# A change to a kernel

A Trainium2 kernel in raw Bass. Each change is traced through the code before it is run; then its result is given, and at the end why.

## The inputs

From the reference program:

~~~python
kernel_name = 'mk_gps_d1_gnn_r8_305a37'
~~~

The reference program's inputs, by name, type and shape:

~~~text
x: float32 [12500, 256]
src: int32 [200000]
dst: int32 [200000]
L0_gnn_weight: float32 [256, 256]
L0_gnn_attn_l: float32 [4, 64]
L0_gnn_attn_r: float32 [4, 64]
L0_mix_Wq: float32 [256, 256]
L0_mix_Wk: float32 [256, 256]
L0_mix_Wv: float32 [256, 256]
L0_mix_Wm: float32 [256, 256]
L0_mix_W1: float32 [512, 512]
L0_mix_W2: float32 [512, 256]
L0_mix_g1: float32 [256]
L0_mix_b1: float32 [256]
L0_mix_g2: float32 [256]
L0_mix_b2: float32 [256]
L0_ffn_sW1: float32 [256, 256]
L0_ffn_sb1: float32 [256]
L0_ffn_sW2: float32 [256, 128]
L0_ffn_sb2: float32 [128]
L0_ffn_sW3: float32 [128, 256]
L0_ffn_sb3: float32 [256]
L0_ffn_eW1: float32 [4, 256, 128]
L0_ffn_eb1: float32 [4, 128]
L0_ffn_eW2: float32 [4, 128, 64]
L0_ffn_eb2: float32 [4, 64]
L0_ffn_eW3: float32 [4, 64, 256]
L0_ffn_eb3: float32 [4, 256]
L0_ffn_gW: float32 [256, 4]
L0_ffn_gb: float32 [4]
~~~

## The kernel

This version passes the check below. Parts that the changes do not touch are left out, as marked.

~~~python
import math
from contextlib import ExitStack
import concourse.bass as bass
from concourse import mybir
F32 = mybir.dt.float32
F32R = mybir.dt.float32r
I32 = mybir.dt.int32
ALU = mybir.AluOpType
ACT = mybir.ActivationFunctionType
AXX = mybir.AxisListType.X
N_NODES = 12500
C = 256
HEADS, HEAD_CH = 4, 64
MIX_HEADS, MIX_CH = 8, 32
EXPERTS, TOPK = 4, 2
LN_EPS, ATT_EPS = 1e-5, 1e-6
P = 128
R = 128
T = 4
GR = R * T
NG = -(-N_NODES // GR)
LAST_T = 2
LAST_R = (N_NODES - (NG - 1) * GR) // LAST_T
LAST_AT = (NG - 1) * GR
CK = C // P
BANK = 512
LINE, HALF_LINE = 64, 32
MOVING, HELD = 0, 1
XT_W = C + HEADS
XA_W = XT_W + HEADS
KX_W = C + 2
XA_PITCH = KX_PITCH = 288
QUAD = 32
PARTS = (0, 8, 16)
E1_BANKS, Q_BANK, MT2_BANK = (4, 6, 7, 1), 2, 2
LAST_E1, LAST_OUT, S2_BANK = (6, 2, 3, 4), (6, 7, 2, 3), 7
END_E1, END_OUT, END_LOGITS, END_LOGITS_AT = (1, 5, 3, 6), (0, 1), 4, 2 * P
W_AT, W_TOTAL = {}, 0
for _name, _chunks, _cols in (("Wq", 2, 256), ("W1", 4, 512), ("W2", 4, 256), ("sW1", 2, 256), ("sW2", 2, 128),
                              ("sW3", 1, 256), ("eW1", 8, 128), ("eW3", 2, 256)):
    W_AT[_name] = (W_TOTAL, _cols)
    W_TOTAL += _chunks * _cols
SEMAPHORES = (
    "base", "den", "den_rows", "dx", "e1_mm", "e1_relu", "e2_hi", "e2_lo", "e2_mm", "e2_relu", "e2g",
    "g_hi", "g_split", "gate_rows", "gates", "gath0", "gath1", "gb", "gnn", "gw", "h_lo", "h_mm", "h_relu", "hb_mm", "ident", "lg", "lg_mm", "lt_mm",
    "idx0", "idx1", "k_exp", "kden", "k_hi", "k_mm", "k_split", "kf", "kvT", "kv_mm", "kx", "kxT", "kxs", "kxt_mm", "mT",
    "mT_hi", "m_mm", "m_norm", "masks", "mt", "mv_m", "mv_x1", "mv_y", "mv_z", "out", "out_mm", "p1_act",
# ... lines 48 to 54 stand in the diff
def gps_layer(nc, A):
    ctx = ExitStack()
    with ctx:
        used = [0]
        def sb(name, shape, dt=F32, stack=ctx, side=None):
            lines = -(-4 * math.prod(shape[1:]) // LINE)
            if side is not None and used[0] % 2 != side:
                stack.enter_context(nc.sbuf_tensor(name + "_side", [P, LINE // 4], F32))
                used[0] += 1
            made = stack.enter_context(nc.sbuf_tensor(name, shape, dt))
            if -(-4 * math.prod(shape[1:]) // HALF_LINE) % 2:
                stack.enter_context(nc.sbuf_tensor(name + "_fill", [P, HALF_LINE // 4], F32))
            used[0] += lines
            return made
        S = {name: ctx.enter_context(nc.semaphore("s_" + name)) for name in SEMAPHORES}
        def tiles(g):
            return LAST_T if isinstance(g, int) and g == NG - 1 else T
        def nodes(g):
            return LAST_R if isinstance(g, int) and g == NG - 1 else R
        def pair_of(pair, t):
            return (2 * pair, 2 * pair + 1) if t == T else (pair,)
        def xn_done(groups):
            return T * (NG - 1) + LAST_T if isinstance(groups, int) and groups == NG else T * groups
        def due(count):
            return not isinstance(count, int) or count > 0
        table_xt = nc.dram_tensor("table_xt", [N_NODES, XT_W], F32)
        table_al = nc.dram_tensor("table_al", [N_NODES, HEADS], F32)
        def rows_of_groups(ap):
            return (ap[0:LAST_AT].rearrange("(g p j) n -> g p (j n)", p=R, j=T),
                    ap[LAST_AT:N_NODES].rearrange("(p j) n -> p (j n)", j=LAST_T))
        def group_of(rows, g):
            return rows[1] if nodes(g) == LAST_R else rows[0][g]
        xt_rows, al_rows = rows_of_groups(table_xt.ap()), rows_of_groups(table_al.ap())
        xT_hi_rows = nc.dram_tensor("xT_hi_table", [NG, P, CK * GR], F32).ap()
        xT_lo_rows = nc.dram_tensor("xT_lo_table", [NG, P, CK * GR], F32).ap()
        rn_rows = nc.dram_tensor("rn_table", [NG, R, 2 * T], F32).ap()
        x_rows, out_rows = rows_of_groups(A["x"]), rows_of_groups(A["out"])
        def flat(t):
            return t[:].rearrange("p j n -> p (j n)")
# ... lines 94 to 113 left out
        neg_half = sb("neg_half", [R, T])
        eps = sb("eps", [R, T])
        scale_rows = sb("scale_rows", [R, T, QUAD])
        rn1 = [sb(f"rn1_{n}", [R, 2, T]) for n in range(2)]
        rn2 = [sb(f"rn2_{n}", [R, 2, T]) for n in range(2)]
        xb = [sb(f"xb{n}", [R, T, C]) for n in range(2)]
        bn = [sb(f"bn_{n}", [R, T, 6]) for n in "xmyz"]
        mv = [sb(f"mv_{n}", [R, T, 2]) for n in "xmyzv"]
        rs = [sb(f"rs_{n}", [R, T]) for n in "xmyzv"]
        nm = [sb(f"nm_{n}", [R, T]) for n in "xmyzv"]
        veps = [sb(f"veps_{n}", [R, T]) for n in "xmyzv"]
        nmean = [sb(f"nmean_{n}", [R, T]) for n in "xmyzv"]
        LX, LM, LY, LZ = (0, 4), 1, 2, 3
        for n in range(2):
            nm[LX[n]] = rn1[n][:, 1, :]
        ctx0, before_ctx0 = ExitStack(), used[0]
        wk_raw = sb("wk_raw", [P, CK, C], stack=ctx0)
# ... lines 131 to 148 left out
        x1T_hi = [sb(f"x1T_hi{n}", [P, CK, GR], F32R, stack=ctx1, side=HELD) for n in range(2)]
# ... lines 150 to 160 left out
        xn1 = [sb(f"xn1_{n}", [R, T, C], stack=ctx1) for n in range(2)]
        xr_hi = [sb(f"xr_hi{n}", [R, T, KX_PITCH], F32R, stack=ctx1, side=MOVING) for n in range(2)]
# ... lines 163 to 175 left out
        xmid = [sb(f"xmid{n}", [R, T, C]) for n in range(2)]
# ... lines 177 to 234 left out
                step(i, i % 2)
        def dma16(v, par):
            return 16 * (v // 2 + 1) if isinstance(v, int) else 8 * (v - par) + 16
        def in_two(dma, out, in_, sem, rows=R):
            at = (rows - 1) // 16 * 16
            dma.dma_start(out[0:at], in_[0:at]).then_inc(S[sem], 16)
            dma.dma_start(out[at:rows], in_[at:rows]).then_inc(S[sem], 16)
        def load_idx(sp, v, par):
            n, t = nodes(v), tiles(v)
            for k, of in enumerate((src_rows, dst_rows)):
                sp.dma_start(idx[par][0:n, k, 0:t], group_of(of, v)).then_inc(S[f"idx{par}"], 16)
        def wr(name, chunks):
            at, cols = W_AT[name]
            return w_raw[:, at:at + chunks * cols].rearrange("p (c n) -> p c n", c=chunks)
        def rows_of(name):
            return A[name].rearrange("(c p) n -> p c n", p=P)
        def column(name):
            return A[name].rearrange("(c p) -> p c", p=P)
        plain_parts = [(0, W_AT["W1"][0] + 2 * 512), (W_AT["sW1"][0], W_AT["eW1"][0] + 2 * 128),
                       (W_AT["eW1"][0] + 2 * 128, W_TOTAL)]
        def leave_phase1(eng):
            eng.wait_ge(S["p1_pe"], 1)
            eng.wait_ge(S["p1_act"], 1)
            eng.wait_ge(S["p1_dve"], 1)
            eng.wait_ge(S["p1_pool"], 1)
        @block.sync
        def _(sp):
            def load_x(v, par, prefix):
                in_two(sp, flat(xb[par])[:, 0:tiles(v) * C], group_of(x_rows, v), f"{prefix}{par}", nodes(v))
            def store_xT(v, par):
                sp.wait_ge(S["x1T"], v + 1)
                sp.dma_start(xT_hi_rows[v], flat(x1T_hi[par]).bitcast(F32)).then_inc(S[f"xo{par}"], 16)
                sp.dma_start(xT_lo_rows[v], flat(x1T_lo[par]).bitcast(F32)).then_inc(S[f"xo{par}"], 16)
                in_two(sp, rn_rows[v], flat(rn1[par]), f"xo{par}")
            def load_xT(v, par):
                sp.dma_start(flat(xT_hi[par]).bitcast(F32), xT_hi_rows[v]).then_inc(S[f"xl{par}"], 16)
                sp.dma_start(flat(xT_lo[par]).bitcast(F32), xT_lo_rows[v]).then_inc(S[f"xl{par}"], 16)
            def load_rn(v, par):
                in_two(sp, flat(rn2[par]), rn_rows[v], f"y{par}")
# ... lines 274 to 281 stand in the diff
            sp.dma_start(attn_bc[:, 1, :], A["L0_gnn_attn_l"].rearrange("h d -> (h d)").partition_broadcast(P)).then_inc(
                S["w_first"], 16)
            sp.wait_ge(S["xn1"], T)
            load_x(2, 0, "x")
            def load(to, of):
                sp.dma_start(to, of, allow_slow_non_contiguous=True).then_inc(S["w_later"], 16)
            def load_weights(v):
                if v == 2:
                    load(wr("Wq", 2), rows_of("L0_mix_Wq"))
                elif v == 3:
                    load(wr("W1", 4)[:, 0:2, :], rows_of("L0_mix_W1")[:, 0:2, :])
                elif v == 4:
                    load(wr("W1", 4)[:, 2:4, :], rows_of("L0_mix_W1")[:, 2:4, :])
                elif v == 5:
                    load(wr("W2", 4), rows_of("L0_mix_W2"))
                elif v == 6:
                    load(wr("sW1", 2), rows_of("L0_ffn_sW1"))
                    load(wr("sW2", 2), rows_of("L0_ffn_sW2"))
                elif v == 7:
                    load(wr("sW3", 1), rows_of("L0_ffn_sW3"))
                    load(wr("eW3", 2), A["L0_ffn_eW3"].rearrange("e g n -> (e g) n").rearrange(
                        "(q p) n -> p q n", p=P))
                elif v == 8:
                    load(wr("eW1", 8), A["L0_ffn_eW1"].rearrange("e (c p) n -> p (e c) n", p=P))
                elif v == 9:
                    load(wv[:], rows_of("L0_mix_Wv"))
                    load(gw_raw[:], rows_of("L0_ffn_gW"))
                elif v == 10:
                    load(wm[:], rows_of("L0_mix_Wm"))
                    load(g1_col[:], column("L0_mix_g1"))
                elif v == 11:
                    load(b1_col[:], column("L0_mix_b1"))
                    load(s1_bias[:], column("L0_ffn_sb1"))
                    load(s2_bias[:], column("L0_ffn_sb2"))
                elif v == 12:
                    load(e1_bias[:], A["L0_ffn_eb1"].rearrange("e p -> p e"))
                    load(e2_bias[:], A["L0_ffn_eb2"].rearrange("e g -> (e g)").rearrange("(q p) -> p q", p=P))
                elif v == 13:
                    load(g2_bc[:], A["L0_mix_g2"].partition_broadcast(R))
# ... lines 321 to 328 left out
            def phase1(v, par):
                if not isinstance(v, int) or v + 3 < NG:
                    sp.wait_ge(S["xn1"], xn_done(v + 2))
                    load_x(v + 3, 1 - par, "x")
                elif v + 2 <= NG:
                    sp.wait_ge(S["xn1"], xn_done(v + 2))
                    load_x((v + 3) % 2, (v + 3) % 2, "y")
                    load_idx(sp, (v + 3) % 2, (v + 3) % 2)
                if isinstance(v, int) and v == NG - 3:
                    sp.wait_ge(S["xo0"], 4 * dma16(NG - 3, 0))
                    load_xT(0, 0)
                    load_rn(0, 0)
                if isinstance(v, int) and v == NG - 2:
                    sp.wait_ge(S["xo1"], 4 * dma16(NG - 2, 1))
# ... lines 343 to 354 left out
            sp.wait_ge(S["xo0"], 4 * dma16(NG - 1, 0))
            sp.wait_ge(S["xo1"], 4 * dma16(NG - 2, 1))
# ... lines 357 to 361 left out
            def phase2(i, par, a=True, c=True, more=True, next_xT=True):
                if next_xT:
                    sp.wait_ge(S["xT_free"], i)
# ... lines 365 to 368 left out
                if c:
                    if due(i - 1):
                        sp.wait_ge(S["out"], i - 1)
                    in_two(sp, out_rows[0][i - 2], flat(xmid[par]), f"st{par}")
# ... lines 373 to 378 left out
            sp.wait_ge(S["xT_free"], 1)
# ... lines 380 to 391 left out
            for pair in range(2):
                cols = slice(pair * C, (pair + 1) * C)
                sp.wait_ge(S["t_out"], pair + 1)
                in_two(sp, out_rows[1][:, cols], flat(xmid[0])[:, cols], "st0", LAST_R)
# ... lines 396 to 398 left out
        def _(pe):
            def transposes(src, b, done, norm=None, before=0, t=T):
# ... lines 401 to 406 left out
                last.then_inc(S[done], 1)
            def tile(t, c, j):
                return t[:, c, j * R:(j + 1) * R]
            def p1_transpose(v, par):
                if due(v):
                    pe.wait_ge(S["x1T"], v)
                transposes(xn1[par], 0, "x1t", "xn1", T * v, tiles(v))
            def p1_k(v, par):
                pe.wait_ge(S["x1T"], v + 1)
# ... lines 416 to 418 left out
                for j in range(t):
                    for c in range(CK):
                        last = split_mm(pe, rowt(2, j, t), (tile(x1T_hi[par], c, j), tile(x1T_lo[par], c, j)),
                                        (wk_hi[:, c, :], wk_lo[:, c, :]), c == 0, c == CK - 1)
                last.then_inc(S["k_mm"], 1)
            def p1_table(v, par, pair):
                if due(2 * v + pair):
                    pe.wait_ge(S["xts"], 2 * v + pair)
                for j in pair_of(pair, tiles(v)):
                    for c in range(CK):
                        last = split_mm(pe, psum[0:R, 4 + j % 2, 0:XA_W],
                                        (tile(x1T_hi[par], c, j), tile(x1T_lo[par], c, j)),
                                        (wx_hi[:, c, 0:XA_W], wx_lo[:, c, 0:XA_W]), c == 0, c == CK - 1)
                last.then_inc(S["xt_mm"], 1)
            def p1_kx(v, par, pair, first=False, last=False):
                if pair == 0:
                    pe.wait_ge(S["k_split"], v + 1)
                    pe.wait_ge(S["x_split"], v + 1)
                n, t = nodes(v), tiles(v)
                for j in pair_of(pair, t):
                    for q in range(CK):
                        part = slice(q * P, (q + 1) * P)
                        end = split_mm(pe, psum[:, 6 + q, 0:KX_W], (k_hi[par][0:n, j, part], k_lo[par][0:n, j, part]),
                                       (xr_hi[par][0:n, j, 0:KX_W], xr_lo[par][0:n, j, 0:KX_W]),
# ... lines 443 to 485 left out
            def w1_part(half, o, b, x, t=T):
                for c in range(CK):
                    k = 2 * half + c
# ... lines 489 to 492 left out
            def first_k(half):
                for j in (2 * half, 2 * half + 1):
                    for c in range(CK):
                        last = split_mm(pe, rowt(2, j), (tile(x1T_hi[0], c, j), tile(x1T_lo[0], c, j)),
# ... lines 497 to 499 left out
            for half, done in enumerate(("x1t_first", "x1t")):
                for j in range(2):
                    pe.wait_ge(S["xn1"], 2 * half + j + 1)
                    for c in range(CK):
                        last = pe.transpose(psum[:, 4 * half + c, j * R:(j + 1) * R],
                                            xn1[0][:, 2 * half + j, c * P:(c + 1) * P], ident[0:R, 0:R])
                last.then_inc(S[done], 1)
            pe.wait_ge(S["wk_split"], 1)
            pe.wait_ge(S["x1T_first"], 1)
            first_k(0)
            pe.wait_ge(S["x1T"], 1)
            first_k(1).then_inc(S["k_mm"], 1)
            p1_transpose(1, 1)
            pe.wait_ge(S["w_split1"], 1)
# ... lines 514 to 574 left out
            def phase2(i, par, second=False):
# ... lines 576 to 581 left out
                w1_part(0, 3, 7, xT_old).then_inc(S["xT_free"], 1)
# ... lines 583 to 720 left out
            def end_turn():
# ... lines 722 to 742 left out
                for q, done in enumerate(("t_e2", "e2_lo")):
                    pe.wait_ge(S[done], 1 if q == 0 else i - 1)
# ... lines 745 to 754 left out
            def turn1():
# ... lines 756 to 759 left out
                w1_part(0, 3, 7, xT0).then_inc(S["xT_free"], 1)
# ... lines 761 to 783 left out
            last_turn()
            end_turn()
        @block.scalar
        def _(act):
            def normalize(out, src, which, done, t=T):
                for j in range(t):
                    act.activation(out[:, j, :], src(j), ACT.Identity, bias=nm[which][:, j:j + 1],
                                   scale=rs[which][:, j:j + 1]).then_inc(S[done], 1)
            def p1_norm(v, par):
                act.wait_ge(S["rs_x1"], v + 1)
                if due(v - 1):
                    act.wait_ge(S["x1t"], v - 1)
                if due(v - 1):
                    act.wait_ge(S["x_split"], v - 1)
                normalize(xn1[par], lambda j: xb[par][:, j, :], LX[par], "xn1", tiles(v))
            def p1_copyT(v, par):
                act.wait_ge(S["x1t"], v + 1)
                if due(2 * (v - 1)):
                    act.wait_ge(S["xt_mm"], 2 * (v - 1))
                if due(4 * dma16(v - 2, par)):
                    act.wait_ge(S[f"xo{par}"], 4 * dma16(v - 2, par))
                t = tiles(v)
                act.activation(x1T_hi[par][:, :, 0:t * R], colT(0, 2, t), ACT.Copy).then_inc(S["x1T_hi"], 1)
            def phase1(v, par, more=2):
                act.wait_ge(S["k_mm"], v + 1)
                if due(v - 1):
                    act.wait_ge(S["k_split"], v - 1)
                t = tiles(v)
                act.activation(kf[par][:, 0:t, :], rows4(2, t), ACT.Exp).then_inc(S["k_exp"], 1)
                if more >= 1:
                    p1_copyT(v + 1, 1 - par)
                for pair in range(2):
                    act.wait_ge(S["xt_mm"], 2 * v + pair + 1)
                    if pair == 0:
                        if due(4 * dma16(v - 2, par)):
                            act.wait_ge(S[f"tab{par}"], 4 * dma16(v - 2, par))
                    to = slice(2 * pair, 2 * pair + 2) if t == T else slice(pair, pair + 1)
                    of = slice(4, 6) if t == T else slice(4 + pair, 5 + pair)
                    act.activation(als[par][:, to, :], psum[0:R, of, XT_W:XA_W], ACT.Copy)
# ... lines 823 to 829 stand in the diff
                               ACT.Copy).then_inc(S[done], 1)
            p1_norm(1, 1)
            phase1(0, 0)
            phase1(1, 1)
            steps(act, phase1, 2, NG - 3)
            act.wait_ge(S["w_later"], 16 * LATER_LOADS)
            for v in range(NG - 3, NG):
                phase1(v, v % 2, more=NG - 1 - v)
                if v == NG - 2:
                    act.wait_ge(S["w2_mean"], 1)
                    for k in range(4):
                        act.activation(wslice(w_hi, "W2", k), wslice(w_raw, "W2", k), ACT.Identity,
                                       bias=w2_nmean[:, k:k + 1])
                if v == NG - 1:
                    for c in range(CK):
                        act.activation(wslice(w_hi, "W1", 2 + c), wslice(w_raw, "W1", 2 + c), ACT.Identity,
                                       scale=g1_col[:, c:c + 1])
                lo, hi = plain_parts[v - (NG - 3)]
                act.activation(w_hi[:, lo:hi], w_raw[:, lo:hi], ACT.Copy).then_inc(S["w_hi"], 1)
            def p2_exp(i):
                act.wait_ge(S["q_min"], i + 1)
                n = tiles(i) * R
                act.activation(qf[:, :, 0:n], qf[:, :, 0:n], ACT.Exp).then_inc(S["q_exp"], 1)
            p2_exp(0)
            act.wait_ge(S["kxt_mm"], 1)
            act.activation(kxT[:], psum[:, 4:6, 0:C], ACT.Copy).then_inc(S["kxT"], 1)
            act.wait_ge(S["p1_pe"], 1)
            act.activation(g_hi[:], psum[:, 5, :].rearrange("p (q n) -> p q n", q=CK),
                           ACT.Copy).then_inc(S["g_hi"], 1)
            act.drain().then_inc(S["p1_act"], 1)
            def relu_split(out, hi, b, bias, count, mm, done, t=T):
                if due(count):
                    act.wait_ge(S[mm], count)
                act.activation(out[:, 0:t * R], colT(b, t=t), ACT.Relu, bias=bias)
                act.activation(hi[:, 0:t * R], colT(b, t=t), ACT.Relu, bias=bias).then_inc(S[done], 1)
            def copy_scales(i, t=T):
                act.wait_ge(S["scale_t"], i - 1)
                for j in range(t):
# ... lines 868 to 870 left out
            def expert(i, e, bank, t=T):
                act.wait_ge(S["e1_mm"], 4 * (i - 2) + e + 1)
                act.activation(e1[:, e, 0:t * R], colT(bank, t=t), ACT.Relu,
                               bias=e1_bias[:, e:e + 1]).then_inc(S["e1_relu"], 1)
            def soft_exp(i, a, c):
                act.wait_ge(S["soft_sub"], i + 1)
                part = slice(0 if c else 1, 2 if a else 1)
                act.activation(soft_e[:, part, :, :], soft[:, part, :, :], ACT.Exp).then_inc(S["soft_exp"], 1)
            def phase2(i, par, second=False):
# ... lines 880 to 884 left out
                def z_rows():
# ... lines 886 to 888 left out
                    normalize(row_z, lambda j: xmid[par][:, j, :], LZ, "z_norm")
# ... lines 890 to 946 left out
            def second_shared(i, bank=S2_BANK, t=T):
                act.wait_ge(S["s2_mm"], i - 1)
                n = t * R
                act.activation(relu[2][:, 0, 0:n], colT(bank, t=t), ACT.Relu,
                               bias=s2_bias[:, 0:1]).then_inc(S["s2_out"], 1)
                act.drain()
                act.activation(s2_hi[:, 0:n], relu[2][:, 0, 0:n], ACT.Copy).then_inc(S["s2_relu"], 1)
            def second_experts(i, t=T):
                n = t * R
                for q in range(2):
                    act.wait_ge(S["e2_mm"], 2 * (i - 2) + q + 1)
                    act.activation(relu[0][:, q, 0:n], colT(2 + q, t=t), ACT.Relu,
                                   bias=e2_bias[:, q:q + 1]).then_inc(S["e2_relu"], 1)
# ... lines 960 to 962 left out
            def last_turn():
# ... lines 964 to 968 left out
                normalize(row_z, lambda j: xmid[par][:, j, :], LZ, "z_norm")
# ... lines 970 to 994 left out
            def end_turn():
# ... lines 996 to 998 left out
                normalize(row_z, lambda j: xmid[par][:, j, :], LZ, "z_norm", t)
# ... lines 1000 to 1049 left out
        def _(dve):
            tt, ts, stt = dve.tensor_tensor, dve.tensor_scalar, dve.scalar_tensor_tensor
            def stats(which, tiles, src):
                for j in tiles:
                    dve.bn_stats(bn[which % 4][:, j, :], src(j))
            def aggregate(which, done):
                dve.drain()
                for j in range(T):
                    last = dve.bn_aggr(mv[which][:, j, :], bn[which % 4][:, j, :])
                last.then_inc(S[done], 1)
            def p1_stats(v, par):
                dve.drain()
                if due(2 * dma16(v, par)):
                    dve.wait_ge(S[f"x{par}"], 2 * dma16(v, par))
                if due(v - 1):
                    dve.wait_ge(S["rs_x1"], v - 1)
                stats(LX[par], range(tiles(v)), lambda j: xb[par][:, j, :])
                aggregate(LX[par], "mv_x1")
            def p1_lowT(v, par):
                dve.wait_ge(S["x1T_hi"], v + 1)
                t = tiles(v)
                now = slice(0, t * R)
                tt(x1T_lo[par][:, :, now], colT(0, 2, t), x1T_hi[par][:, :, now], ALU.subtract).then_inc(S["x1T"], 1)
            def phase1(v, par, more=2):
                if due(v - 1):
                    dve.wait_ge(S["kx"], v - 1)
                t = tiles(v)
                dve.wait_ge(S["xn1"], xn_done(v + 1))
                if isinstance(v, int) and v < 2:
                    dve.wait_ge(S["xr_ones"], 1)
                dve.tensor_copy(xr_hi[par][:, 0:t, 0:C], xn1[par][:, 0:t, :]).then_inc(S["xr_hi"], 1)
                if more >= 2:
                    p1_stats(v + 2, par)
                dve.wait_ge(S["k_exp"], v + 1)
                k = kf[par][:, 0:t, :]
                ts(k, k, 1.0, None, ALU.min)
                dve.drain()
                stt(k, rows4(2, t), 1.0, k, ALU.add, ALU.max).then_inc(S["kf"], 1)
                if more >= 1:
                    p1_lowT(v + 1, 1 - par)
                dve.drain()
# ... lines 1091 to 1100 stand in the diff
            tt(wk_lo[:], wk_raw[:], wk_hi[:], ALU.subtract).then_inc(S["wk_split"], 1)
            for half, (of, done) in enumerate((("x1T_hi_first", "x1T_first"), ("x1T_hi", "x1T"))):
# ... lines 1103 to 1108 stand in the diff
                   attn_bc[:, s, :].unsqueeze(1).broadcast_to([P, CK, C]), ALU.mult)
            dve.drain()
            for s in range(2):
                dve.reduce_sum(wx_raw[:, :, C + HEADS * s:C + HEADS * (s + 1)],
                               attn_prod[:, s, :, :].rearrange("p c (h d) -> p c h d", h=HEADS), AXX)
            dve.drain()
            dve.tensor_copy(wx_hi[:, :, 0:XA_W], wx_raw[:])
            dve.drain()
            tt(wx_lo[:, :, 0:XA_W], wx_raw[:], wx_hi[:, :, 0:XA_W], ALU.subtract).then_inc(S["w_split1"], 1)
            phase1(0, 0)
            phase1(1, 1)
            steps(dve, phase1, 2, NG - 3)
            w2 = w_raw[:, W_AT["W2"][0]:W_AT["W2"][0] + 4 * C].rearrange("p (k n) -> p k n", k=4)
            per = MIX_HEADS // CK
            def small_constants():
                dve.memset(head_mask[:], 0.0)
                dve.drain()
                for h in range(P // MIX_CH):
                    dve.memset(head_mask[h * MIX_CH:(h + 1) * MIX_CH, h * MIX_CH:(h + 1) * MIX_CH], 1.0)
                dve.wait_ge(S["w_later"], 16 * LATER_LOADS)
                for e in range(EXPERTS):
                    hi, lo = PARTS[0] + e, PARTS[1] + e
                    tt(gate_sel[:, e // 2, e % 2 * HEAD_CH:(e % 2 + 1) * HEAD_CH],
                       ident[:, hi:hi + 1].broadcast_to([P, HEAD_CH]),
                       ident[:, lo:lo + 1].broadcast_to([P, HEAD_CH]), ALU.add)
                dve.reduce_sum(low_rows[:, 0:QUAD], ident[:].rearrange("p (j r) -> p r j", r=QUAD), AXX)
                dve.reduce_sum(third[:], ident[:, PARTS[2]:PARTS[2] + 8], AXX)
                dve.tensor_copy(ob_hi[0:QUAD, :], ob_raw[0:QUAD, :])
                dve.wait_ge(S["zeroed"], 1)
                dve.tensor_copy(gate_w[:, :, 0:EXPERTS], gw_raw[:])
                dve.drain()
                ts(third[:], third[:], -1.0, None, ALU.mult)
                dve.reduce_sum(w2_nmean[:], w2, AXX)
                for q in range(CK):
                    at = [d + q * per for d in (0, MIX_HEADS)]
                    tt(den_sel[:, q, :].rearrange("p (h n) -> p h n", h=per),
                       low_rows[:, at[0]:at[0] + per].unsqueeze(2).broadcast_to([P, per, MIX_CH]),
                       low_rows[:, at[1]:at[1] + per].unsqueeze(2).broadcast_to([P, per, MIX_CH]), ALU.add)
                dve.reduce_sum(low_rows[:, QUAD:QUAD + 1], low_rows[:, MIX_HEADS:2 * MIX_HEADS], AXX)
                dve.drain()
                ts(low_rows[:, QUAD:QUAD + 1], low_rows[:, QUAD:QUAD + 1], -1.0, None, ALU.mult)
                ts(w2_nmean[:], w2_nmean[:], -1.0 / C, None, ALU.mult).then_inc(S["w2_mean"], 1)
                stt(out_bias[0:QUAD, :], ob_hi[0:QUAD, :], third[0:QUAD, :], ob_raw[0:QUAD, :], ALU.mult, ALU.add)
            def second_parts(n):
# ... lines 1153 to 1155 left out
                if n == 1:
                    for k in range(4):
                        stt(wslice(w_lo, "W2", k), wslice(w_raw, "W2", k), w2_nmean[:, k:k + 1],
                            wslice(w_hi, "W2", k), ALU.add, ALU.subtract)
# ... lines 1160 to 1165 left out
            def feature_high(i, bank=6):
# ... lines 1167 to 1169 left out
                stt(now, colT(bank, 2, t), 0.0, now, ALU.max, ALU.add).then_inc(S["q"], 1)
# ... lines 1171 to 1178 left out
            for c in range(CK):
                stt(wslice(w_lo, "W1", 2 + c), wslice(w_raw, "W1", 2 + c), g1_col[:, c:c + 1],
                    wslice(w_hi, "W1", 2 + c), ALU.mult, ALU.subtract)
# ... lines 1182 to 1187 left out
            for q in range(CK):
                at = kden[:, q, :].rearrange("p (d n) -> p d n", n=MIX_HEADS)[:, :, q * per:(q + 1) * per]
                last = ts(at, head_mask[:, 0:P:MIX_CH].unsqueeze(1).broadcast_to([P, QUAD // MIX_HEADS, per]),
                          kx[:, q, C:C + 1], None, ALU.mult)
# ... lines 1192 to 1194 left out
            def soft_chain_in(i, par, a, c, bank=5, at=0):
                if a:
                    dve.wait_ge(S[f"gath{par}"], 8 * dma16(i, par))
                    tt(soft[:, 1, :, :], ag[par][:], xg[par][:, :, C:C + HEADS], ALU.add)
                    dve.drain()
                if c:
                    dve.wait_ge(S["lt_mm"], i - 1)
                    rows = psum[0:R, bank, at:at + P].rearrange("p (j n) -> p j n", j=T)
                    tt(soft[:, 0, :, :], rows[:, :, 0:EXPERTS],
                       gb_bc[:].unsqueeze(1).broadcast_to([R, T, EXPERTS]), ALU.add)
                if a:
                    stt(soft[:, 1, :, :], soft[:, 1, :, :], 0.01, soft[:, 1, :, :], ALU.mult, ALU.max)
# ... lines 1207 to 1214 left out
            def soft_chain_out(i, a, c):
# ... lines 1216 to 1221 left out
                last = tt(s, s, m.unsqueeze(3).broadcast_to(s.shape), ALU.mult)
# ... lines 1223 to 1225 left out
            def compare(i):
                g = soft[:, 0, :, :]
                for n, op in enumerate((ALU.is_ge, ALU.is_gt)):
# ... lines 1229 to 1232 left out
                tt(cm, cm, beats[:].rearrange("p e n j -> p (e n j)").unsqueeze(1).broadcast_to(
                    [R, T, 2 * EXPERTS * EXPERTS]), ALU.mult)
                dve.drain()
                dve.reduce_sum(rank[:], cmpb[:].rearrange("p t e n j -> p t e (n j)"), AXX)
            def top_weights(i):
# ... lines 1238 to 1242 left out
                stt(top_e[:], rank[:], float(TOPK), top_e[:], ALU.is_lt, ALU.mult)
# ... lines 1244 to 1248 left out
                tt(top_e[:], top_e[:], top_s[:].unsqueeze(2).broadcast_to([R, T, EXPERTS]), ALU.mult)
# ... lines 1250 to 1256 left out
            def one_over_den(i, bank=6):
                dve.wait_ge(S["den"], i + 1)
                t = tiles(i)
                rows = slice(0, t * QUAD)
                rden = psum[rows, bank, P:P + R]
                ts(rden, psum[rows, bank, 0:R], ATT_EPS, None, ALU.add)
# ... lines 1263 to 1267 left out
                for j in range(t):
                    part = slice(j * QUAD, (j + 1) * QUAD)
                    last = stt(rdenT[part, j * R:(j + 1) * R], rden_hi[part, 0:R], low_rows[part, QUAD:QUAD + 1],
                               psum[part, bank, P:P + R], ALU.mult, ALU.add)
                last.then_inc(S["den_rows"], 1)
            def y_stats_end(i, t=T):
# ... lines 1274 to 1276 left out
                aggregate(LY, "mv_y")
            def residual(v, par, tiles, signal=True):
# ... lines 1279 to 1281 left out
                for j in tiles:
                    last = stt(base[:, j, :], xb[par][:, j, :], rn2[par][:, 0, j:j + 1], b2_bc[:], ALU.mult, ALU.add)
                if T - 1 in tiles and signal:
                    last.then_inc(S["t"], 1)
            def graph_layer(v, par):
# ... lines 1287 to 1289 left out
                for h in range(HEADS):
                    for j in range(tiles(v)):
                        part = xg[par][:, j, h * HEAD_CH:(h + 1) * HEAD_CH]
                        al = soft_e[:, 1, j, h:h + 1]
                        if h == 0:
                            last = ts(gnn[:, j, :], part, al, rn2[par][:, 1, j:j + 1], ALU.mult, ALU.add)
                        else:
                            last = stt(gnn[:, j, :], part, al, gnn[:, j, :], ALU.mult, ALU.add)
# ... lines 1298 to 1300 left out
            def phase2(i, par, a=True, b=True, c=True, more=True, second=False):
# ... lines 1302 to 1319 left out
                if second:
# ... lines 1321 to 1323 left out
                    tt(bv, bv, gnn[:].unsqueeze(2).broadcast_to([R, T, HEADS, HEAD_CH]), ALU.add).then_inc(S["base"], 1)
# ... lines 1325 to 1334 left out
                if b and c and not second:
# ... lines 1336 to 1338 left out
                    tt(bv, bv, gnn[:].unsqueeze(2).broadcast_to([R, T, HEADS, HEAD_CH]), ALU.add).then_inc(S["base"], 1)
# ... lines 1340 to 1347 left out
                if a:
                    t = tiles(i)
                    now = slice(0, t * R)
                    for q in range(CK):
                        dve.wait_ge(S["dx"], 2 * i + q + 1)
                        tt(qf[:, q, now], qf[:, q, now], colT(6 + q, t=t), ALU.mult).then_inc(S["q_den"], 1)
# ... lines 1354 to 1359 left out
                if c:
# ... lines 1361 to 1364 left out
                    for q in range(2):
                        tt(relu[0][:, q, :], relu[0][:, q, :], colT(4 + q), ALU.mult).then_inc(S["e2g"], 1)
                if a:
# ... lines 1368 to 1372 left out
                    aggregate(LM, "mv_m")
# ... lines 1374 to 1379 left out
                if b:
# ... lines 1381 to 1384 left out
                    for j in range(T):
                        last = stt(xmid[1 - par][:, j, :], rowt(0, j), rs[LY][:, j:j + 1], g2_bc[:],
                                   ALU.mult, ALU.mult)
# ... lines 1388 to 1391 left out
                    tt(xmid[1 - par][:], xmid[1 - par][:], base[:], ALU.add).then_inc(S["xmid"], 1)
# ... lines 1393 to 1395 left out
                    stats(LZ, range(T), lambda j: xmid[1 - par][:, j, :])
                    aggregate(LZ, "mv_z")
# ... lines 1398 to 1401 left out
                if c:
                    if due(i - 1):
                        dve.wait_ge(S["out_mm"], i - 1)
                    tt(xmid[par][:], xmid[par][:], rows4(2), ALU.add).then_inc(S["out"], 1)
            def gated(i, t=T):
                now = slice(0, t * R)
                dve.wait_ge(S["gb"], i - 1)
                for q in range(2):
                    dve.wait_ge(S["e2_relu"], 2 * (i - 2) + q + 1)
                    tt(relu[0][:, q, now], relu[0][:, q, now], colT(4 + q, t=t), ALU.mult).then_inc(S["e2g"], 1)
# ... lines 1412 to 1415 left out
            def s2_low(i, t=T):
                now = slice(0, t * R)
                dve.wait_ge(S["s2_relu"], i - 1)
                tt(s2_lo[:, now], relu[2][:, 0, now], s2_hi[:, now], ALU.subtract).then_inc(S["t_s2"], 1)
            def z_low(i, t=T):
                now = slice(0, t * R)
                dve.wait_ge(S["z_hi"], i - 1)
                tt(z_lo[:, :, now], colT(0, 2, t), z_hi[:, :, now], ALU.subtract).then_inc(S["zT"], 1)
            def last_turn():
                i, par, t = NG, NG % 2, LAST_T
                now = slice(0, t * R)
                to = xmid[1 - par]
# ... lines 1428 to 1435 left out
                tt(bv, bv, gnn[:].unsqueeze(2).broadcast_to([R, T, HEADS, HEAD_CH]), ALU.add)
# ... lines 1437 to 1449 left out
                for j in range(t):
                    last = stt(to[:, j, :], rowt(0, j, t), rs[LY][:, j:j + 1], g2_bc[:], ALU.mult, ALU.mult)
                last.then_inc(S["y"], 1)
                dve.drain()
                tt(to[:, 0:t, :], to[:, 0:t, :], base[:, 0:t, :], ALU.add)
# ... lines 1455 to 1457 left out
                aggregate(LZ, "mv_z")
                s2_low(i)
                gated(i)
            def end_turn():
                i, par, t = NG + 1, (NG + 1) % 2, LAST_T
                now = slice(0, t * R)
# ... lines 1464 to 1468 left out
                for pair in range(2):
                    at, b = xmid[1 - par][:, 2 * pair:2 * pair + 2, :], LAST_OUT[2 * pair]
                    last = tt(at, at, psum[0:R, b:b + 2, 0:C], ALU.add)
# ... lines 1472 to 1478 left out
                for q in range(2):
                    dve.wait_ge(S["e2_relu"], 2 * (i - 2) + q + 1)
                    tt(relu[0][:, q, now], relu[0][:, q, now], colT(4 + q, t=t), ALU.mult).then_inc(S["e2g"], 1)
                for q, done in enumerate(("t_e2", "e2_lo")):
                    dve.wait_ge(S["e2_hi"], 2 * (i - 2) + q + 1)
                    tt(h_lo[:, q, now], relu[0][:, q, now], h_hi[:, q, now], ALU.subtract).then_inc(S[done], 1)
                for j in range(t):
                    at = xmid[par][:, j, :]
                    dve.wait_ge(S["out_mm"], i - 2 + j + 1)
                    tt(at, at, psum[0:R, END_OUT[j], 0:C], ALU.add).then_inc(S["t_out"], 1)
            def over_den(i, bank):
                for q in range(CK):
                    dve.wait_ge(S["dx"], 2 * i + q + 1)
                    tt(qf[:, q, :], qf[:, q, :], colT(bank + q), ALU.mult).then_inc(S["q_den"], 1)
# ... lines 1493 to 1497 left out
            def message_stats(i):
# ... lines 1499 to 1503 left out
                aggregate(LM, "mv_m")
            def turn0():
                dve.wait_ge(S["kv_mm"], 1)
                for q in range(CK):
                    last = tt(kvT[:, q, :], psum[:, 1, q * P:(q + 1) * P], head_mask[:], ALU.mult)
# ... lines 1509 to 1520 left out
            def turn1():
# ... lines 1522 to 1536 left out
                tt(bv, bv, gnn[:].unsqueeze(2).broadcast_to([R, T, HEADS, HEAD_CH]), ALU.add).then_inc(S["base"], 1)
# ... lines 1538 to 1541 left out
                for j in range(T):
                    last = stt(xmid[0][:, j, :], rowt(0, j), rs[LY][:, j:j + 1], g2_bc[:], ALU.mult, ALU.mult)
                last.then_inc(S["y"], 1)
                dve.drain()
                tt(xmid[0][:], xmid[0][:], base[:], ALU.add).then_inc(S["xmid"], 1)
                dve.drain()
                stats(LZ, range(T), lambda j: xmid[0][:, j, :])
                aggregate(LZ, "mv_z")
                feature_low(2, Q_BANK)
                soft_chain_in(1, 1, True, False)
                dve.memset(scaleT[:].bitcast(F32), 0.0)
                feature_high(2, Q_BANK)
                soft_chain_out(1, True, False)
            one_over_den(0)
            turn0()
            turn1()
            dve.wait_ge(S["masks"], 1)
            dve.wait_ge(S["gw"], 16)
            phase2(2, 0, second=True)
            steps(dve, phase2, 3, NG - 1)
            phase2(NG - 1, (NG - 1) % 2, more=False)
            last_turn()
            end_turn()
        @block.gpsimd
        def _(pool):
            ptt, pts = pool.tensor_tensor, pool.tensor_scalar
            def rstd(which, mvs, count, done, plus_one=None):
                if due(count):
                    pool.wait_ge(S[mvs], count)
                ptt(veps[which][:], mv[which][:, :, 1], eps[:], ALU.add)
                pts(nmean[which][:], mv[which][:, :, 0], -1.0, None, ALU.mult)
                pool.drain()
                ptt(rs[which][:], veps[which][:], neg_half[:], ALU.pow)
                pool.drain()
                if plus_one is not None:
                    pts(plus_one, rs[which][:], 1.0, None, ALU.add)
                ptt(nm[which][:], nmean[which][:], rs[which][:], ALU.mult).then_inc(S[done], 1)
            pool.memset(ident[:], 0.0)
            pool.memset(neg_half[:], -0.5)
            pool.memset(eps[:], LN_EPS)
# ... lines 1582 to 1588 stand in the diff
            for n in range(2):
                pool.memset(xr_hi[n][:, :, C:C + 1].bitcast(F32), 1.0)
                pool.memset(xr_hi[n][:, :, C + 1:C + 2].bitcast(F32), 0.0)
                last = pool.memset(xr_lo[n][:, :, C:C + 2].bitcast(F32), 0.0)
            last.then_inc(S["xr_ones"], 1)
            def p1_rstd(v, par):
                if due(T * (v - 1)):
                    pool.wait_ge(S["xn1"], T * (v - 1))
                if due(4 * dma16(v - 2, par)):
                    pool.wait_ge(S[f"xo{par}"], 4 * dma16(v - 2, par))
                rstd(LX[par], "mv_x1", v + 1, "rs_x1", plus_one=rn1[par][:, 0, :])
            def phase1(v, par, more=True):
                pool.wait_ge(S["xr_hi"], v + 1)
                if due(v - 1):
                    pool.wait_ge(S["kx"], v - 1)
                ptt(xr_lo[par][:, :, 0:C], xn1[par][:], xr_hi[par][:, :, 0:C], ALU.subtract).then_inc(S["x_split"], 1)
                if more:
                    p1_rstd(v + 2, par)
                pool.wait_ge(S["k_hi"], v + 1)
                ptt(k_lo[par][:], kf[par][:], k_hi[par][:], ALU.subtract).then_inc(S["k_split"], 1)
            p1_rstd(1, 1)
            phase1(0, 0)
            pool.memset(beats[:], 1.0)
            pool.memset(scale_rows[:], 0.0)
            pool.drain()
            for at in (PARTS[0], PARTS[2]):
                pool.memset(scale_rows[:, :, at + EXPERTS:at + EXPERTS + 1], 1.0)
            for n, sign in ((0, 1), (1, -1)):
                last = pool.affine_select(out=beats[:, :, n, :], in_=beats[:, :, n, :], compare_op=ALU.is_gt, fill=0.0,
                                          base=0, pattern=[[sign, EXPERTS], [-sign, EXPERTS]], channel_multiplier=0)
            last.then_inc(S["masks"], 1)
            phase1(1, 1)
            steps(pool, phase1, 2, NG - 3)
            for v in range(NG - 3, NG):
                phase1(v, v % 2, more=v + 2 < NG)
            pool.drain().then_inc(S["p1_pool"], 1)
            def gathers(par, tiles):
                for j in tiles:
# ... lines 1627 to 1630 left out
            def low(out, src, hi, done):
                ptt(out, src, hi, ALU.subtract).then_inc(S[done], 1)
            def phase2(i, par, a=True, b=True, c=True, more=True):
# ... lines 1634 to 1650 left out
                if b:
                    if due(i - 1):
                        pool.wait_ge(S["y"], i - 1)
                    rstd(LY, "mv_y", i, "rs_y")
                if a:
                    if due(T * i):
                        pool.wait_ge(S["m_norm"], T * i)
                    rstd(LM, "mv_m", i + 1, "rs_m")
                if b:
                    if due(T * (i - 1)):
                        pool.wait_ge(S["z_norm"], T * (i - 1))
                    rstd(LZ, "mv_z", i, "rs_z")
            def last_turn():
                i, now = NG, slice(0, LAST_T * R)
# ... lines 1665 to 1667 left out
                rstd(LY, "mv_y", i, "rs_y")
                pool.wait_ge(S["z_norm"], T * (i - 1))
                rstd(LZ, "mv_z", i, "rs_z")
            def turn0():
# ... lines 1672 to 1677 left out
                rstd(LM, "mv_m", 1, "rs_m")
                gathers(1, (2, 3))
                pool.drain()
            def turn1():
# ... lines 1682 to 1685 left out
                rstd(LM, "mv_m", 2, "rs_m")
                rstd(LY, "mv_y", 1, "rs_y")
                rstd(LZ, "mv_z", 1, "rs_z")
# ... lines 1689 to 1697 left out
_INS = ["x", "src", "dst", "L0_gnn_weight", "L0_gnn_attn_l", "L0_gnn_attn_r", "L0_mix_Wq", "L0_mix_Wk", "L0_mix_Wv",
# ... lines 1699 to 1715 left out
~~~

## The check

Each version is built for the chip and then run in the instruction-level simulator with its race detector on. The run must end, and the outputs must be finite and agree with the reference within bounds. A version can fail by a data race, a semaphore race, a deadlock, NaN or inf, wrong values, a read of memory that it has not written, or a refusal by the build. The simulator fills memory that was never written with NaN and refuses most reads of bytes that still belong to an earlier tile. The race detector takes semaphore waits and drains, with what follows from them, as order. Queue order serves between TensorE's matmuls and transposes, except in the row-tile case below; on another engine it does not order a compute instruction's write after an earlier compute instruction's read, whatever the distance. It also counts as data races, when nothing orders them, two engines on one PSUM bank and 32-partition quadrant, reads included; two matmuls from different row tiles of one tiling mode into one bank and quadrant; and two Pool instructions in which different Q7 cores both read or both write the same 16 partitions, the cores being counted from each operand's start partition. A wait on an engine's compute instruction covers its earlier compute instructions. Most reads of SBUF or PSUM bytes last written under another tensor's name are refused, padding included.

## Change 1, to the kernel above

~~~diff
--- before.py
+++ after.py
@@ -48,7 +48,7 @@
     "p1_dve", "p1_pe", "p1_pool", "q", "q_den", "q_exp", "q_min", "q_mm", "qz", "qz_hi", "rs_m", "rs_x1", "rs_y",
     "rs_z", "s1_lo", "s1_mm", "s1_relu", "s2_lo", "s2_mm", "s2_out", "s2_relu", "scaleT", "scale_t", "soft_exp", "soft_sub",
     "st0", "st1", "t", "tab0", "tab1", "tables", "top_exp", "w2", "w2_mean", "w_first", "w_hi", "w_later", "w_lo",
-    "w_split1", "wk", "wk_split", "xT_free", "xl0", "xl1", "xo0", "xo1", "x0", "x1", "x1T", "x1T_hi", "x1t", "x_split", "x_first", "x1t_first", "x1T_first", "x1T_hi_first", "xmid", "xn1", "xr_hi",
+    "w_split1", "wk", "wk_split", "xT_free", "xl0", "xl1", "xo0", "xo1", "x0", "x1", "x1T", "x1T_hi", "x1t", "x_split", "x_first", "rs_first", "mv_first", "x1t_first", "x1T_first", "x1T_hi_first", "xmid", "xn1", "xr_hi",
     "xr_ones", "t_e2", "t_out", "t_s1", "t_s2", "xt_mm", "xts", "y", "y0", "y1", "zT", "zf", "z_hi", "z_norm", "zeroed", "zt",
 )
 FIRST_LOADS, LATER_LOADS = 3, 27
@@ -274,8 +274,8 @@
             for half, sem in enumerate(("x_first", "x0")):
                 cols = slice(2 * half * C, 2 * (half + 1) * C)
                 in_two(sp, flat(xb[0])[:, cols], group_of(x_rows, 0)[:, cols], sem)
+            sp.dma_start(wk_raw[:], rows_of("L0_mix_Wk")).then_inc(S["wk"], 16)
             load_x(1, 1, "x")
-            sp.dma_start(wk_raw[:], rows_of("L0_mix_Wk")).then_inc(S["wk"], 16)
             sp.dma_start(wx_raw[:, :, 0:C], rows_of("L0_gnn_weight")).then_inc(S["w_first"], 16)
             sp.dma_start(attn_bc[:, 0, :], A["L0_gnn_attn_r"].rearrange("h d -> (h d)").partition_broadcast(P)).then_inc(
                 S["w_first"], 16)
@@ -823,7 +823,11 @@
                     act.activation(xts[par][:, to, :], psum[0:R, of, 0:XT_W], ACT.Copy).then_inc(S["xts"], 1)
                 if more >= 2:
                     p1_norm(v + 2, par)
-            p1_norm(0, 0)
+            for half, ready in enumerate(("rs_first", "rs_x1")):
+                act.wait_ge(S[ready], 1)
+                for j in (2 * half, 2 * half + 1):
+                    act.activation(xn1[0][:, j, :], xb[0][:, j, :], ACT.Identity, bias=nm[LX[0]][:, j:j + 1],
+                                   scale=rs[LX[0]][:, j:j + 1]).then_inc(S["xn1"], 1)
             for half, (of, done) in enumerate((("x1t_first", "x1T_hi_first"), ("x1t", "x1T_hi"))):
                 act.wait_ge(S[of], 1)
                 act.activation(x1T_hi[0][:, :, 2 * half * R:2 * (half + 1) * R], colT(4 * half, 2, 2),
@@ -1091,10 +1095,16 @@
                 dve.tensor_copy(k_hi[par][:, 0:t, :], k).then_inc(S["k_hi"], 1)
             dve.wait_ge(S["x_first"], 32)
             stats(LX[0], (0, 1), lambda j: xb[0][:, j, :])
+            dve.drain()
+            for j in (0, 1):
+                last = dve.bn_aggr(mv[LX[0]][:, j, :], bn[LX[0] % 4][:, j, :])
+            last.then_inc(S["mv_first"], 1)
             dve.wait_ge(S["x0"], 32)
             stats(LX[0], (2, 3), lambda j: xb[0][:, j, :])
-            aggregate(LX[0], "mv_x1")
-            p1_stats(1, 1)
+            dve.drain()
+            for j in (2, 3):
+                last = dve.bn_aggr(mv[LX[0]][:, j, :], bn[LX[0] % 4][:, j, :])
+            last.then_inc(S["mv_x1"], 1)
             dve.wait_ge(S["wk"], 16)
             dve.tensor_copy(wk_hi[:], wk_raw[:])
             dve.drain()
@@ -1103,6 +1113,7 @@
                 part = slice(2 * half * R, 2 * (half + 1) * R)
                 dve.wait_ge(S[of], 1)
                 tt(x1T_lo[0][:, :, part], colT(4 * half, 2, 2), x1T_hi[0][:, :, part], ALU.subtract).then_inc(S[done], 1)
+            p1_stats(1, 1)
             dve.wait_ge(S["w_first"], 16 * FIRST_LOADS)
             for s in range(2):
                 tt(attn_prod[:, s, :, :], wx_raw[:, :, 0:C],
@@ -1582,7 +1593,16 @@
             pool.drain()
             pool.affine_select(out=ident[:], in_=ident[:], compare_op=ALU.not_equal, fill=1.0, base=0,
                                pattern=[[-1, P]], channel_multiplier=1).then_inc(S["ident"], 1)
-            rstd(LX[0], "mv_x1", 1, "rs_x1", plus_one=rn1[0][:, 0, :])
+            for half, (of, done) in enumerate((("mv_first", "rs_first"), ("mv_x1", "rs_x1"))):
+                two = slice(2 * half, 2 * half + 2)
+                pool.wait_ge(S[of], 1)
+                ptt(veps[LX[0]][:, two], mv[LX[0]][:, two, 1], eps[:, two], ALU.add)
+                pts(nmean[LX[0]][:, two], mv[LX[0]][:, two, 0], -1.0, None, ALU.mult)
+                pool.drain()
+                ptt(rs[LX[0]][:, two], veps[LX[0]][:, two], neg_half[:, two], ALU.pow)
+                pool.drain()
+                ptt(nm[LX[0]][:, two], nmean[LX[0]][:, two], rs[LX[0]][:, two], ALU.mult).then_inc(S[done], 1)
+            pts(rn1[0][:, 0, :], rs[LX[0]][:], 1.0, None, ALU.add)
             pool.memset(gate_w[:], 0.0)
             pool.memset(ob_raw[0:QUAD, :], 0.0)
             pool.memset(out_bias[:].bitcast(F32), 0.0).then_inc(S["zeroed"], 1)
~~~

### Trace

1. The hunks in order.
   - Names: `rs_first` and `mv_first` join SEMAPHORES.
   - sync: the `wk_raw` load moves ahead of `load_x(1, 1, "x")`.
   - scalar: `p1_norm(0, 0)` becomes two halves, on `rs_first` and `rs_x1`. It touches xn1[0], xb[0], nm[0] (= rn1[0][:, 1, :]), rs[0] and `xn1`.
   - vector, statistics: the aggregate of group 0 is split, columns 0-1 on `mv_first` and 2-3 on `mv_x1`. It touches bn[0] and mv[0].
   - vector, order: `p1_stats(1, 1)` moves behind the x1T_lo loop.
   - gpsimd: `rstd` for group 0 is unrolled in halves over veps, nmean, rs and nm. The `plus_one` write to rn1[0][:, 0, :] now stands after the loop.

2. Semaphore counts.
   - `mv_first` and `rs_first` each get one increment and one wait of 1.
   - `mv_x1` still gets 1 for group 0, from `last.then_inc(S["mv_x1"], 1)`, and 2 from `p1_stats(1, 1)`.
   - `rs_x1` gets 1 at the second half, then 2 from `p1_rstd(1, 1)`.
   - `xn1` still receives four increments from the scalar engine.
   - No wait can be met by a different increment. `wk` stays 16, one DMA.

3. Does the moved wk load starve anything? The loads involved carry no waits, so SP issues them all. x1 is first wanted by `p1_stats(1, 1)`: 2*dma16(1,1) = 32, two DMAs of 16. This closes.

4. Vector engine, bn[0]. LX[0] = 0 and LX[1] = 4, and 4 % 4 = 0, so groups 0 and 1 share bn[0].
   - Stats of columns 0-1, drain, then aggr of 0-1: write before read is ordered.
   - Stats of 2-3 write other columns than the aggr of 0-1 reads.
   - The second drain precedes the aggr of 2-3.
   - `p1_stats(1, 1)` rewrites bn[0], and its first line is `dve.drain()`, which orders it after both aggregates.

5. Could the moved `p1_stats(1, 1)` close a cycle?
   - Vector waits `wk`, `x1T_hi_first`, `x1T_hi`.
   - Scalar gives these after `x1t_first` and `x1t`, and only then runs `p1_norm(1, 1)`, which needs rs_x1 >= 2.
   - The tensor engine gives x1t from xn1 1 to 4, which need only `rs_first` and `rs_x1` >= 1.
   - Vector then reaches `p1_stats(1, 1)`, mv_x1 becomes 2, the Pool engine gives rs_x1 = 2, scalar gives xn1 5 to 8, and `p1_transpose(1, 1)` goes on.
   - `w_split1` needs only `w_first`. There is no cycle in the printed lines.

6. Scalar halves. The first reads xb[0] columns 0-1, rs and nm columns 0-1. x_first -> mv_first -> rs_first orders all of them. The second follows x0 -> mv_x1 -> rs_x1. SP overwrites xb[0] only after xn1 >= 4; vector's reads are covered because scalar waited on what followed them.

7. PSUM with the earlier first half. Transposes of half 0 fill banks 0-1 and of half 1 banks 4-5. Scalar reads banks 0-1 after `x1t_first`, vector after `x1T_hi_first`. Bank 0 is next written by `p1_transpose(1, 1)`, which waits x1T >= 1, the last of vector's two reads. No two engines meet on a bank.

8. Pool halves.
   - eps and neg_half are memset before the `pool.drain()` in front of affine_select.
   - veps to pow and pow to nm each have a drain between.
   - The second half uses other columns.
   - Every operand starts at partition 0, so the cores keep to their own partitions.
   - The operands are SBUF, and `ptt` and `pts` are used as before.

9. The `plus_one` write. `rstd` issued `pts(plus_one, ...)` before the nm product that carries `.then_inc(S[done], 1)`, so rs_x1 covered it. The new code issues `pts(rn1[0][:, 0, :], rs[LX[0]][:], 1.0, None, ALU.add)` after the product that raises `rs_x1`. Its inputs are safe, since the pow is drained. Who reads rn1[0][:, 0, :]? `store_xT(0, 0)` does: `in_two(sp, rn_rows[v], flat(rn1[par]), ...)`. Its printed wait is `sp.wait_ge(S["x1T"], v + 1)`, that is x1T >= 1.

10. Does x1T >= 1 lead back past the `pts`? The chain runs x1T <- vector <- x1T_hi <- scalar <- x1t <- tensor <- xn1 = 4 <- rs_x1 = 1 <- the nm product. The `pts` stands behind that product. Vector's other waits up to there are x_first, x0, wk, x1T_first's source and x1T_hi; none is a later Pool increment. A wait on a compute instruction covers it and the engine's earlier compute instructions, never the following one. For Pool the Trainium skill's GPSIMD page says completion gates what waits on the instruction's semaphore and does not hold back the next Pool instruction.

11. Could SP wait on something later before storing group 0? `phase1(0)` begins with xn1 >= xn_done(2) = 8, which depends on rs_x1 = 2, a Pool increment after the `pts`. That would order it if the store came later. The call of `store_xT` is left out, but the counts place it.
   - NG = 25.
   - In `phase1(22)`, before any store in its printed part, SP waits xo0 >= 4*dma16(22, 0) = 4*192 = 768.
   - One group adds 4 DMAs * 16 = 64 to its xo, and even groups 0 to 22 are 12, which makes 768.
   - So group 22 must already be stored before that point, in an earlier turn.
   - The same holds for `phase1(23)`: xo1 >= 4*192 = 768 covers the 12 odd groups 1 to 23.
   - Therefore a turn v stores group v+1, and group 0 is stored before `phase1(0)` reaches xn1 >= 8. The last SP wait printed ahead of it is xn1 >= T = 4, which stems from the same rs_x1 = 1.

12. Does another SP wait order it? A wait on `zeroed` or the like might stand in the left-out lines; the printed ones show none before the first store. So the Pool write of rn1[0][:, 0, :] and the SP DMA read of it are unordered. In time the `pts` follows the product at once while the DMA comes after transposes and copies, so the values would likely be right; the detector counts order, not time.

13. Weighing. Splits, counts, drains and banks hold, with no deadlock seen. The one fault is the late `pts` against the DMA of rn1[0] in `store_xT(0, 0)`: a write and a read that only queue position and luck separate. It is certain on every schedule if no unseen wait intervenes. The forecast is a data race on rn1_0; the remaining doubt is the omitted call site.

Verdict before the run: it fails with a data race (chance of passing: 13 in 100).

### Result

The version failed with a data race.

~~~text
RaceCondition: Single-core race (core 0)
READ(rn1_0) without proper synchronization with prior op WRITE(rn1_0) which is Pool instruction #18, but this READ is only synchronized with Pool instructions through #17. The current op is SDMA packets on HWDGE queue of SP (qSPDynamicHW) engines 0,1,2,3,4,5,6,7,8,9,10,11,12,13,14,15 (#14 on engine 0).
Prior Instruction I-5536 :  PL TensorScalarPtr out=[dt.float32@rn1_0_set:[[8, 128], [1, 4]]] in=[dt.float32@rs_x_set:[[4, 128], [1, 4]], 1] op0=AluOpType.add reverse0=False op1=AluOpType.bypass reverse1=False apply_transpose=False is_tensor_scalar_addr=False is_scalar_tensor_tensor=False is_tensor_tensor_scan=False negate_second_output=False 
Current Instruction I-68 :  SP DMACopy out=[dt.float32@rn_table_set:[[8, 112], [1, 8]]] in=[dt.float32@rn1_0_set:[[8, 112], [1, 8]]] queue=qSPDynamicHW mode=Copy oob_is_err=True cce_op=AluOpType.bypass single_packet=False ant_dge_precooked=True  update:S[s_xo0]+=16
~~~

## Trying a fix

Step 9 of the trace found this: Pool instruction #18 is the `pts` into `rn1[0][:, 0, :]`, and the store of group 0 (`rn_table`, DMA #14 on engine 0) is ordered only through #17, the product that raises `rs_x1`. The write has to stand ahead of that increment, after the drained `pow`.

~~~diff
--- before.py
+++ after.py
@@ -1602,6 +1602,6 @@
                 ptt(rs[LX[0]][:, two], veps[LX[0]][:, two], neg_half[:, two], ALU.pow)
                 pool.drain()
+                pts(rn1[0][:, 0, two], rs[LX[0]][:, two], 1.0, None, ALU.add)
                 ptt(nm[LX[0]][:, two], nmean[LX[0]][:, two], rs[LX[0]][:, two], ALU.mult).then_inc(S[done], 1)
-            pts(rn1[0][:, 0, :], rs[LX[0]][:], 1.0, None, ALU.add)
             pool.memset(gate_w[:], 0.0)
             pool.memset(ob_raw[0:QUAD, :], 0.0)
~~~

Each half now writes its two columns of `rn1[0][:, 0, :]` after the drained `pow` and ahead of the signalling product, so `rs_x1` covers all four columns and the chain to `x1T` reaches the store. Counts and space stay unchanged, and the column pairs do not overlap. What remains is a second fault hidden behind the first, for example around the moved `p1_stats(1, 1)`; its drains and waits appear sufficient. Chance of passing: 91 in 100.

The patched version passed the check.

The run confirms that both `plus_one` halves ahead of the signalling product order the store, and that no further fault was hidden; the patched version was not run on a chip. The patch cures the fault. It keeps both halves of the change and gives up only the single four-column write, now two writes of two columns, the first of which precedes `rs_first`.

## Why change 1 failed

A wait on a compute instruction covers that instruction and the engine's earlier compute instructions, never the one behind. The check's text gives the first part, and the message shows the second: the read is ordered through #17 and not through #18. Before the change, `rstd` issued the `plus_one` write ahead of its increment, and that protected the store.

On a chip the order is missing too: the Trainium skill's GPSIMD page ties completion to what waits on the instruction's own semaphore. A late write would store stale values in rn_table, which `residual` uses by way of rn2. The path between is long, so this is possible rather than likely, and not run.

The trace in hindsight. The forecast was right. Step 9 found the displaced write, and step 10 decided the case. Step 11's counts hold: NG = 25, 4 * 192 = 768, and 12 groups at 64 make 768. Its "a turn v stores group v+1" is an inference, because the call of `store_xT` is left out. The message settles the doubts of steps 11 and 12: no unseen wait orders the DMA after the `pts`. Step 5 is loose in two places. `wk` comes from the load on sync and not from scalar, and `w_split1` needs more than `w_first`: it also stands behind vector's earlier waits and behind `p1_stats(1, 1)`, which waits for `x1`. Neither closes a cycle, because the loads for `wk` and `x1` are issued without a printed wait. Step 7's banks rest partly on `colT` and `rowt`, which are not printed; the patched version passed, so the check found no collision there. Step 12's likely right values are a guess that no run shows.

To carry over. When a helper is unrolled, compare which writes stood before its semaphore increment. A write moved behind the increment loses every reader that was ordered only through that increment, while a reader that waits for the increment of a later compute instruction of the same engine is still covered, so follow each such reader's wait back to the exact instruction.
